# A change to a kernel

A Trainium2 kernel in raw Bass. Each change is traced through the code before it is run; then its result is given, and at the end why.

## The inputs

From the reference program:

~~~python
kernel_name = 'mk_vit_tower_postln_d2_tok_img1024_r4_d6d796'
~~~

The reference program's inputs, by name, type and shape:

~~~text
x: float32 [16, 96, 96, 3]
L0_tok_W_proj: float32 [256, 768]
L0_tok_b_proj: float32 [256]
L0_tok_pos_emb: float32 [36, 256]
L0_attn_Wq: float32 [256, 256]
L0_attn_Wk: float32 [64, 256]
L0_attn_Wv: float32 [64, 256]
L0_attn_W1: float32 [1024, 256]
L0_attn_W2: float32 [256, 1024]
L0_ffn_fast_b: float32 [16, 16]
L0_ffn_w_fc: float32 [1024, 256]
L0_ffn_w_proj: float32 [256, 1024]
L0_ffn_u: float32 [1024, 16]
L0_ffn_v: float32 [16, 256]
L0_ffn_gate: float32 []
L1_attn_Wqkv: float32 [256, 768]
L1_attn_Wout: float32 [256, 256]
L1_ffn_ln_w: float32 [256]
L1_ffn_ln_b: float32 [256]
L1_ffn_router_w: float32 [256, 8]
L1_ffn_gate_w: float32 [8, 256, 512]
L1_ffn_up_w: float32 [8, 256, 512]
L1_ffn_down_w: float32 [8, 512, 256]
L1_ffn_sh_gate: float32 [256, 512]
L1_ffn_sh_up: float32 [256, 512]
L1_ffn_sh_down: float32 [512, 256]
~~~

## The kernel

This version passes the check below. Parts that the changes do not touch are left out, as marked.

~~~python
from contextlib import ExitStack
import numpy as np
import concourse.bass as bass
from concourse import mybir
ALU = mybir.AluOpType
ACT = mybir.ActivationFunctionType
F32 = mybir.dt.float32
F32R = mybir.dt.float32r
BF16 = mybir.dt.bfloat16
I32 = mybir.dt.int32
AX = mybir.AxisListType
P = 128
IMAGES = 16
SEQ = 36
TOK = IMAGES * SEQ
HALF = TOK // 2
PAD = 608
D = 256
DC = D // P
PATCH = 768
PC = PATCH // P
HID = 1024
HC = HID // P
HD = 16
KVW = 4 * HD
# ... lines 26 to 29 left out
EXPERTS = 8
INNER = 512
IC = INNER // P
# ... lines 33 to 35 left out
SLOTS = EXPERTS
STEPS = TOK // PART - 1
assert SLOTS * PART >= TOK - PART
SETS = 4
# ... lines 40 to 44 left out
CONST = {}
# ... lines 46 to 51 left out
def program(nc, patches, w_patch, patch_bias, pos, qkv0, w1, w2, w_fc, w_proj, u, v, fast_b, gate, qkv1, w_out,
            ln_w, ln_b, ln_w_row, ln_b_row, router, experts, shared, consts, out):
    ctx = ExitStack()
    with ctx:
        def sb(name, shape, dt=F32):
            return ctx.enter_context(nc.sbuf_tensor(name, shape, dt))
        def sem(name):
            return ctx.enter_context(nc.semaphore(name))
# ... lines 60 to 74 left out
        pat_sb = under(6, 0, PC, TOK)
# ... lines 76 to 80 left out
        w1_sb = nc.alloc_sbuf_tensor_at("w1_sb", [P, DC, HID], F32, offset=next_place())
# ... lines 82 to 90 left out
        wo_sb = sb("wo_sb", [P, DC, D])
# ... lines 92 to 99 left out
        late = sb("late", [P, 4096])
        osb = late[:, 1536:2560].rearrange("p (n r d) -> p n r d", n=2, r=2)
# ... lines 102 to 105 left out
        oT = sb("oT", [P, DC, TOK])
# ... lines 107 to 125 left out
        t1 = oT[0:RANK, 0, :]
# ... lines 127 to 132 left out
        ident, ones = const("ident"), const("ones")
# ... lines 134 to 136 left out
        smax, srec = sm(32), sm(32)
# ... lines 138 to 146 left out
        yrow = late[:, NT * D:NT * D + SLOTS * D].rearrange("p (a b) -> p a b", a=SLOTS)
        empty = late[:, NT * D + NT * ROW:NT * D + NT * ROW + ROW]
        sflat = soft[:, :, :, :].rearrange("p a b c -> p (a b c)")
        slot_x = sflat[:, 0:SLOTS * ROW].rearrange("p (a b) -> p a b", a=SLOTS)
        xsT = sflat[:, SLOTS * ROW:SLOTS * ROW + 2 * DC * SLOT].rearrange("p (n c t) -> p n c t", n=2, c=DC)
        shmid = big[:, 0:IC * TOK].rearrange("p (a b) -> p a b", a=IC)
        _b = IC * TOK
        mids = big[:, _b:_b + 2 * INNER].rearrange("p (n a) -> p n a", n=2)
        hmT = oT[:, :, :].rearrange("p a b -> p (a b)")[:, 0:2 * INNER].rearrange("p (n c t) -> p n c t", n=2, c=IC)
        lg, gt8, ohot, tmp8 = sm(48), sm(48), sm(48), sm(48)
        half, q4, ratio, here1, here2, ids8 = sm(TH), sm(TH), sm(NT), sm(NT), sm(NT), sm(SLOTS)
# ... lines 158 to 160 left out
        eslot = sm(SLOTS)
        ystats, ymv, yrstd = sm(6), sm(2 * SLOTS), sm(SLOTS)
        posi = sb("posi", [P, NT], I32)
        eint = sb("eint", [P, SLOTS], I32)
        wk = sb("wk", [P, SLOTS * EXPERTS])
        yidx = sb("yidx", [P, SLOTS], I32)
        bidx = sb("bidx", [P, SLOTS], I32)
        ps = ctx.enter_context(nc.psum_tensor("ps", [P, 8, 512], F32))
# ... lines 169 to 175 stand in the diff
        dve_step = sem("dve_step")
        embedded = sem("embedded")
        h_ready = sem("h_ready")
        pads_zero = sem("pads_zero")
        qk_done = sem("qk_done")
        w_grouped = sem("w_grouped")
# ... lines 182 to 188 left out
        k_ready = sem("k_ready")
        k_ready2 = sem("k_ready2")
        s_done = sem("s_done")
        s_sub = sem("s_sub")
        s_exp = sem("s_exp")
        ring_full = sem("ring_full")
# ... lines 195 to 200 stand in the diff
        hi_ready = sem("hi_ready")
        sq_ready = sem("sq_ready")
        x_hi_ready = sem("x_hi_ready")
        x_lo_ready = sem("x_lo_ready")
        t_hi_ready = sem("t_hi_ready")
        t_lo_ready = sem("t_lo_ready")
# ... lines 207 to 209 left out
        mid_ready = sem("mid_ready")
        down_done = sem("down_done")
# ... lines 212 to 241 left out
        slot_ld = [sem(f"slot_ld{s}") for s in range(SLOTS)]
        xs_done, xs_out = sem("xs_done"), sem("xs_out")
        gu_done, th_done, mids_ready = sem("gu_done"), sem("th_done"), sem("mids_ready")
        gated = sem("gated")
        hmT_done, hmT_out = sem("hmT_done"), sem("hmT_out")
# ... lines 247 to 250 left out
        base_ld = [sem(f"base_ld{s}") for s in range(SLOTS)]
# ... lines 252 to 261 left out
        def model(n, H):
            return 4 + 2 * H if n < 2 else 6 * H
        def normed(n, H):
            return 4 + 2 * H if n < 2 else 2 + 2 * H
        def shared_bank(t):
            return (2, 4, 6, 3, 5, 7)[t]
        def up_bank(i, g):
            return (4 if i == 1 else 6 if i % 2 else 0) + g
        def third(H, m):
# ... lines 271 to 276 stand in the diff
            return 3 if n < 2 else 4
        def raw_at(n):
            return 3 * n if n < 2 else 6 + 4 * (n - 2)
        def raw_bank(n, i):
            return (5 + i) if n == 1 else i
        block = ctx.enter_context(nc.Block())
# ... lines 283 to 285 left out
        ring = {}
        for _layer in range(2):
            _steps = [("v", _layer, _s) for _s in range(SETS if _layer else 1)]
            for _s in range(SETS):
                _n = SETS * _layer + _s
# ... lines 291 to 293 left out
            _steps.append(("o", SETS * _layer + SETS - 1))
            for _step in _steps:
                ring[_step] = len(ring)
        def ring_bank(*step):
            return 4 + ring[step] % 2
        def values_at(n):
            return ring[("v", n // SETS, n % SETS if n >= SETS else n // 2)] + 1
        def h_at(stage, H):
            return 4 * stage + 2 * H + 2
        @block.sync
        def _(sp):
            def half_images(H, j):
# ... lines 306 to 314 stand in the diff
            for j in range(3):
                half_images(1, j)
            sp.dma_start(cst[:], consts).then_inc(L["consts"], 16)
            for dst, src in ((u_sb[:], u), (v_sb[:], v), (fb_sb[:], fast_b),
                             (gate_sb[:], gate), (lnw[:], ln_w), (lnb[:], ln_b), (router_sb[:], router)):
                sp.dma_start(dst, src).then_inc(L["small"], 16)
            sp.dma_start(fc_nat, w_fc).then_inc(L["fc"], 16)
            sp.dma_start(w1_sb[:], w1).then_inc(L["w1"], 16)
            sp.wait_ge(o_done, SETS)
            sp.dma_start(w2_sb[:], w2).then_inc(L["w2"], 16)
            sp.dma_start(proj_nat, w_proj).then_inc(L["proj"], 16)
            sp.dma_start(qkv1_sb[:], qkv1).then_inc(L["qkv1"], 16)
            sp.dma_start(wo_sb[:], w_out).then_inc(L["wo"], 16)
            for e in (0, 1, None, 2, 6, 7, 3, 4, 5):
                if e is None:
                    sp.wait_ge(tern_done, 4)
                    sp.dma_start(sh[:], shared).then_inc(L["shared"], 16)
                    continue
                if e == 2:
                    sp.wait_ge(down_done, 8)
                if e == 3:
                    sp.wait_ge(o_done, 2 * SETS)
                sp.dma_start(ex[:, e * EW:(e + 1) * EW], experts[e]).then_inc(in_ex[e], 16)
            sp.wait_ge(zero_ready, 2)
            for s in range(SLOTS):
                sp.dma_start(slot_in[s * SLOT:(s + 1) * SLOT, :], empty).then_inc(slots_zero, 16)
            sp.wait_ge(scattered, 16 * NT)
            for s in range(SLOTS):
                sp.dma_start(slot_x[:, s, :], slot_in[s * SLOT:(s + 1) * SLOT, :]).then_inc(slot_ld[s], 16)
            for H in range(2):
                sp.wait_ge(base_ready, TH * H + TH)
                sp.dma_start(base_rows[H * HALF:(H + 1) * HALF, :].rearrange("(t p) d -> p t d", p=TILE),
                             tm[0:TILE, TH * H:TH * H + TH, :]).then_inc(base_out, 16)
            sp.wait_ge(y_st[0], 16 * (SLOTS // 2))
            sp.wait_ge(y_st[1], 16 * (SLOTS // 2))
        @block.gpsimd
        def _(pool):
# ... lines 352 to 360 left out
            for hh in range(2):
                nc.gpsimd.memset(v17[64 * hh:64 * hh + 64, :, :, hh:16:2, HD:HD + 1].rearrange(
                    "p q r h d -> p (q r) h d"), 1.0).then_inc(v_ones, 1)
                pool.wait_ge(v_ones, hh + 1)
            pool.wait_ge(L["consts"], 16)
            nc.gpsimd.tensor_copy(mask_bf[:, 0:P], ident).then_inc(mask_ready, 1)
# ... lines 367 to 373 left out
            pool.wait_ge(o_done, SETS)
            nc.gpsimd.memset(fb4[:, :, :], 0.0).then_inc(fb_zero, 1)
            pool.wait_ge(fb_zero, 1)
            pool.wait_ge(L["small"], 16 * 7)
            nc.gpsimd.tensor_copy(fb4[:, :, 0:RANK],
                                  fb_sb[:, :].unsqueeze(1).to_broadcast([RANK, 4, RANK])).then_inc(fb_ready, 1)
# ... lines 380 to 382 left out
            for i in range(2 * HC):
                pool.wait_ge(relu_ready, i + 1)
                if i >= 4:
                    pool.wait_ge(mid_ready, 2 * HC + i - 3)
                nc.gpsimd.tensor_tensor(squares[:, i % 4, :], relus[:, i % 4, :], relus[:, i % 4, :],
                                        ALU.mult).then_inc(sq_ready, 1)
            rsqrt(2)
            pool.wait_ge(up_done, 4 * HC)
            pool.wait_ge(mid_ready, 4 * HC)
            nc.gpsimd.memset(vflat[:, 0:512], 0.0).then_inc(v_again, 1)
            pool.wait_ge(v_again, 1)
            for hh in range(2):
                nc.gpsimd.memset(v17[64 * hh:64 * hh + 64, 0, 0:2, hh:16:2, HD:HD + 1], 1.0).then_inc(v_ones, 1)
                pool.wait_ge(v_ones, hh + 3)
            rsqrt(3)
            pool.wait_ge(down_done, 8)
# ... lines 399 to 412 left out
            pool.wait_ge(o_done, 2 * SETS)
# ... lines 414 to 416 left out
            pool.wait_ge(ring_full, ring[("o", 2 * SETS - 1)] + 1)
# ... lines 418 to 422 left out
            pool.wait_ge(slots_zero, 16 * SLOTS)
# ... lines 424 to 432 left out
            pool.wait_ge(slots_zero, 16 * SLOTS)
# ... lines 434 to 446 left out
        def _(act):
# ... lines 448 to 453 left out
            def v_in_grouped(H):
                if H == 0:
                    act.wait_ge(v_ones, 2)
                act.wait_ge(ring_full, ring[("v", 0, H)] + 1)
# ... lines 458 to 464 left out
                last.then_inc(ring_free, 1)
            def v_in(s):
                if s == 0:
                    act.wait_ge(v_ones, 4)
                act.wait_ge(ring_full, ring[("v", 1, s)] + 1)
# ... lines 470 to 475 left out
                last.then_inc(ring_free, 1)
            def softmax_exp(n):
                for h in range(2):
                    act.wait_ge(s_sub, 2 * n + h + 1)
                    x = soft[:, n % 2, 16 * h:16 * h + 16, 0:SEQ]
                    nc.scalar.activation(x, x, ACT.Exp).then_inc(s_exp, 1)
            def weights_in(n):
                for r in range(4):
                    act.wait_ge(ring_full, ring[("p", n, r)] + 1)
# ... lines 485 to 487 left out
                    nc.scalar.activation(pT[:, 4 * r:4 * r + 4, :, :], src, ACT.Copy).then_inc(ring_free, 1)
            def heads_out(n):
                s = n % SETS
                act.wait_ge(ring_full, ring[("o", n)] + 1)
                nc.scalar.activation(oT[:, :, s * 4 * SEQ:(s + 1) * 4 * SEQ].rearrange("p c (b i) -> p c b i", i=SEQ),
                                     bank(ring_bank("o", n)).rearrange("p (c b i) -> p c b i", c=DC, b=4)[:, :, :, 0:SEQ],
                                     ACT.Copy).then_inc(ring_free, 1)
# ... lines 495 to 499 left out
            def first_tanh(i):
                act.wait_ge(up_done, i + 1)
# ... lines 502 to 537 left out
            for k in range(PC):
                act.dma_start(wp_sb[:, k, :], w_patch[:, k, :]).then_inc(L[f"wp{k}"], 16)
            act.dma_start(qkv0_sb, qkv0).then_inc(L["qkv0"], 16)
            act.wait_ge(L["qkv0"], 16)
            for i, at in enumerate((0, 32, D)):
                src = qkv0_sb[:, :, at - at % D:at - at % D + D].rearrange("p k (g h) -> p k g h", g=4)
                nc.scalar.activation(qk0_sb[:, :, i * P:(i + 1) * P].rearrange("p k (g h) -> p k g h", g=4),
                                     src[:, :, :, at % D:at % D + 32], ACT.Copy).then_inc(w_grouped, 1)
# ... lines 546 to 551 left out
            def ternary_out(r):
# ... lines 553 to 557 left out
                nc.scalar.activation(dst, bank(r % 4), ACT.Copy).then_inc(tern_out, 1)
            def x_high(H):
                for m in range(2):
                    act.wait_ge(fm_done, 2 * H + m + 1)
                    nc.scalar.activation(x_hi[:, m, cols(H)], ps[:, 4 + 2 * H + m, 0:HALF],
                                         ACT.Copy).then_inc(x_hi_ready, 1)
            for r in range(2):
                act.wait_ge(u_done, r + 1)
                nc.scalar.activation(uT[:, r * 512:(r + 1) * 512], bank(r), ACT.Copy).then_inc(u_out, 1)
# ... lines 567 to 571 left out
            def low_rank(H):
                act.wait_ge(t_done, 2 * H + 1)
                nc.scalar.activation(t1[:, cols(H)], ps[0:RANK, 4 + 2 * H, 0:HALF], ACT.Copy).then_inc(t1_ready, 1)
            def high_part(H):
                act.wait_ge(t_done, 2 * H + 2)
                nc.scalar.activation(t4[:, cols(H)], ps[:, 5 + 2 * H, 0:HALF], ACT.Copy).then_inc(t_hi_ready, 1)
# ... lines 578 to 580 left out
            for i in range(2 * HC):
                act.wait_ge(up_done, 2 * HC + i + 1)
# ... lines 583 to 587 left out
                nc.scalar.activation(r_hi[:, i % HC, cols(i // HC)], relus[:, i % 4, :],
# ... lines 589 to 594 left out
            heads_out(2 * SETS - 1)
            def shared_tanh(i):
                act.wait_ge(up_done, 4 * HC + 2 * i + 1)
                nc.scalar.activation(shmid[:, i % IC, cols(i // IC)], ps[:, up_bank(i, 0), 0:HALF], ACT.Tanh,
                                     scale=0.5).then_inc(sh_act, 1)
            def experts_rows(pair):
                act.wait_ge(xe_done, pair + 1)
                for t in (2 * pair, 2 * pair + 1):
                    nc.scalar.activation(xe[0:TILE, t, 0:D], ps[0:TILE, xe_bank(t), (t % 2) * D:(t % 2) * D + D],
                                         ACT.Copy, scale=score[0:TILE, t:t + 1]).then_inc(xe_ready, 1)
# ... lines 605 to 611 left out
            for i in range(2, 2 * IC):
                shared_tanh(i)
            def tokens_out(s):
# ... lines 615 to 617 left out
                nc.scalar.activation(xsT[:, s % 2, :, :], bank(0)[:, 0:2 * SLOT].rearrange("p (c t) -> p c t", c=DC),
                                     ACT.Copy).then_inc(xs_out, 1)
            def gate_tanh(s):
                act.wait_ge(gu_done, s + 1)
                if s >= 2:
                    act.wait_ge(hmT_done, s - 1)
                nc.scalar.activation(mids[:, s % 2, :], bank(1 + 2 * (s % 2)), ACT.Tanh, scale=0.5).then_inc(th_done, 1)
            tokens_out(0)
# ... lines 626 to 636 stand in the diff
                    tokens_out(s + 2)
        @block.vector
        def _(dve):
            chain = [0]
            def link(ins):
                chain[0] += 1
                ins.then_inc(dve_step, 1)
                dve.wait_ge(dve_step, chain[0])
            V = nc.vector
            def embedding(H, m):
                dve.wait_ge(embedded, 2 * H + m + 1)
                V.scalar_tensor_tensor(
                    hT[:, m, cols(H)].rearrange("p (b t) -> p b t", t=SEQ),
                    ps[:, 4 + 2 * H + m, 0:HALF].rearrange("p (b t) -> p b t", t=SEQ), pbias[:, m:m + 1],
                    pos_sb[:, m, :].unsqueeze(1).to_broadcast([P, 8, SEQ]), ALU.add, ALU.add).then_inc(h_ready, 1)
            V.memset(blank[:], 0.0).then_inc(blank_zero, 1)
            dve.wait_ge(L["bias"], 32)
            embedding(0, 0)
            embedding(0, 1)
            def ternary_scale(nat, half, nhalf, scale, name):
                dve.wait_ge(L[name], 16)
                link(V.tensor_reduce(scale, nat, AX.X, ALU.add, apply_absolute_value=True))
                link(V.tensor_scalar(scale, scale, 1.0 / nat.shape[2], 1e-5, ALU.mult, ALU.max))
                V.tensor_scalar(half, scale, 0.5, None, ALU.mult)
                link(V.tensor_scalar(nhalf, scale, -0.5, None, ALU.mult))
            def ternary(nat, half, nhalf, b, scratch_read):
                n = nat.shape[2]
                at = (b % 2) * n if n < HID else 0
                scratch = below[:, at:at + n]
# ... lines 666 to 671 left out
            def rope_swap(n):
# ... lines 673 to 677 left out
                V.stream_shuffle(swp[:, 0:w], raws[n % 2][:, 0:w],
                                 [(i // HD) * HD + (i + HD // 2) % HD for i in range(32)]).then_inc(swapped, 1)
            def rope_sin(n):
                dve.wait_ge(swapped, n + 1)
                dve.wait_ge(L["consts"], 16)
                a = chunks_of(n) * 8
                s4 = swp[:, 0:a * SEQ].rearrange("p (a t) -> p a t", t=SEQ)
                V.tensor_tensor(s4, s4, const("sin").unsqueeze(1).to_broadcast([P, a, SEQ]),
                                ALU.mult).then_inc(sin_done, 1)
            def rope_cos(n):
                a = chunks_of(n) * 8
                r4 = raws[n % 2][:, 0:a * SEQ].rearrange("p (a t) -> p a t", t=SEQ)
                V.tensor_tensor(r4, r4, const("cos").unsqueeze(1).to_broadcast([P, a, SEQ]),
                                ALU.mult).then_inc(cos_done, 1)
            def rope_add(n):
# ... lines 693 to 697 left out
                V.tensor_tensor(k, k, swp[:, 2 * HALF:w], ALU.add).then_inc(k_roped, 1)
                if n == 2:
                    dve.wait_ge(down_done, 8)
                V.tensor_tensor(qT[:, :, cols(n % 2)], raw[:, 0:2 * HALF].rearrange("p (a t) -> p a t", a=2),
                                swp[:, 0:2 * HALF].rearrange("p (a t) -> p a t", a=2), ALU.add).then_inc(roped, 1)
                dve.wait_ge(k_roped, n + 1)
            def rope_k(layer, H):
                c = DC if layer else 1
                V.tensor_scalar(k2[:, 0:c, 0, cols(H)], keys(layer, H), const("odd")[:, 0:1], None,
                                ALU.mult).then_inc(k_ready, 1)
            def scores_max(n):
# ... lines 709 to 711 left out
                if n >= 2:
                    dve.wait_ge(ring_full, ring[("p", n - 2, 3)] + 1)
                if n == 0:
                    dve.wait_ge(vb_zero, 2)
                for h in range(2):
                    part = slice(16 * h, 16 * h + 16)
                    V.tensor_tensor(soft[:, n % 2, part, 0:SEQ].rearrange("p (g h) j -> p g h j", g=2),
                                    ps[:, 2 * h:2 * h + 2, 0:8 * SEQ].rearrange("p g (h j) -> p g h j", j=SEQ),
                                    smax[:, part].rearrange("p (g h) -> p g h", g=2).unsqueeze(3).to_broadcast(
                                        [P, 2, 8, SEQ]), ALU.subtract).then_inc(s_sub, 1)
            def scores_norm(n):
                o17 = ps[:, 6:8, 0:16 * (HD + 1)].rearrange("p r (h d) -> p r h d", d=HD + 1)
                dve.wait_ge(o_done, n + 1)
# ... lines 725 to 733 stand in the diff
                rope_sin(n)
                if layer == 0:
                    embedding(1, 0)
                rope_cos(n)
                rope_add(n)
                rope_k(layer, 0)
# ... lines 740 to 773 left out
            def first_gate(i):
                dve.wait_ge(up_act, i + 1)
                m = mid[:, i % HC, cols(i // HC)]
                V.scalar_tensor_tensor(m, m, 1.0, ps[:, i % 4, 0:HALF], ALU.add, ALU.mult).then_inc(mid_ready, 1)
            def residual(n, H, scale=None):
                for m in range(2):
                    dve.wait_ge(down_done, 4 * n + 2 * H + m + 1)
                    s = 1.0 if scale is None else scale(m)
                    V.scalar_tensor_tensor(xT[:, m, cols(H)], ps[:, model(n, H) + m, 0:HALF], s, hT[:, m, cols(H)],
                                           ALU.mult, ALU.add).then_inc(x_ready, 1)
            def moments(src, n, twice=False):
# ... lines 785 to 793 left out
                V.tensor_scalar(veps[0:TILE, :], mv[0:TILE, 1:2 * TH:2], EPS, None, ALU.add).then_inc(var_ready, 1)
# ... lines 795 to 812 left out
            def moments_twice(H):
# ... lines 814 to 821 left out
                V.scalar_tensor_tensor(q4[0:TILE, :], veps2[0:TILE, :], 4.0, veps[0:TILE, :], ALU.mult,
                                       ALU.mult).then_inc(q4_ready, 1)
            def norm_twice(H):
                dve.wait_ge(o_done, 2 * SETS)
# ... lines 826 to 830 left out
            def feature_major(n, H):
                for m in range(2):
                    dve.wait_ge(fm_done, 4 * n + 2 * H + m + 1)
                    V.tensor_copy(hT[:, m, cols(H)], ps[:, 4 + 2 * H + m, 0:HALF]).then_inc(h_ready, 1)
            def x_low(H):
                for m in range(2):
                    dve.wait_ge(x_hi_ready, 2 * H + m + 1)
                    V.tensor_tensor(x_lo[:, m, cols(H)], ps[:, 4 + 2 * H + m, 0:HALF],
                                    x_hi[:, m, cols(H)].bitcast(F32), ALU.subtract).then_inc(x_lo_ready, 1)
# ... lines 840 to 845 left out
            def square_low(i):
# ... lines 847 to 849 left out
                V.tensor_tensor(r_lo[r], squares[:, i % 4, :], r_hi[r].bitcast(F32),
                                ALU.subtract).then_inc(mid_ready, 1)
            attention(0)
            dve.wait_ge(L["small"], 16 * 7)
# ... lines 854 to 865 left out
            whole = u_sb[:, :, :].unsqueeze(2).to_broadcast(B4)
            u_hi, u_lo = u4[:, :, 0:2, 0:RANK].bitcast(F32R), u4[:, :, 2:4, 0:RANK].bitcast(F32R)
            link(V.tensor_copy(u_hi, whole))
            V.tensor_tensor(u_lo, whole, u4[:, :, 0:2, 0:RANK], ALU.subtract).then_inc(u_ready, 1)
# ... lines 870 to 892 left out
            def shared_gate(i):
# ... lines 894 to 896 left out
                dve.wait_ge(up_done, 4 * HC + 2 * i + 2)
                V.scalar_tensor_tensor(m, m, 0.5, ps[:, up_bank(i, 1), 0:HALF], ALU.mult,
                                       ALU.mult).then_inc(mid_ready, 1)
            def experts_input(H):
                for m in range(2):
                    dve.wait_ge(fm_done, 8 + 2 * H + m + 1)
                    V.tensor_scalar(hT[:, m, cols(H)], ps[:, third(H, m), 0:HALF], lnw[:, m:m + 1],
                                    lnb[:, m:m + 1], ALU.mult, ALU.add).then_inc(h_ready, 1)
# ... lines 905 to 928 left out
            V.tensor_scalar(score[0:TILE, :], score[0:TILE, :], 1.0, 0.5, ALU.add, ALU.mult).then_inc(score_ready, 1)
# ... lines 930 to 946 left out
            link(V.tensor_tensor(w6, rank[0:TILE, :].unsqueeze(2).to_broadcast([TILE, NT, STEPS]),
                                 const("steps")[0:TILE, :].unsqueeze(1).to_broadcast([TILE, NT, STEPS]), ALU.is_ge))
            V.tensor_tensor(here1[0:TILE, :], here1[0:TILE, :], rank[0:TILE, :], ALU.add)
            link(V.tensor_reduce(npart[0:TILE, :], w6, AX.X, ALU.add))
            V.scalar_tensor_tensor(first[0:TILE, :], first[0:TILE, :], float(SLOT), here2[0:TILE, :], ALU.mult,
                                   ALU.subtract)
            link(V.scalar_tensor_tensor(posf[0:TILE, :], npart[0:TILE, :], float(PART), here1[0:TILE, :], ALU.mult,
                                        ALU.add))
            link(V.scalar_tensor_tensor(first[0:TILE, :], npart[0:TILE, :], 1.0, first[0:TILE, :], ALU.min, ALU.mult))
            V.tensor_tensor(posi[0:TILE, :], posf[0:TILE, :], first[0:TILE, :], ALU.add).then_inc(pos_ready, 1)
            link(V.tensor_tensor(send, sstart, nslot, ALU.add))
            ws = wk[:, :].rearrange("p (s e) -> p s e", e=EXPERTS)
            link(V.tensor_tensor(ws, const("slot").unsqueeze(2).to_broadcast([P, SLOTS, EXPERTS]),
                                 send.unsqueeze(1).to_broadcast([P, SLOTS, EXPERTS]), ALU.is_ge))
            link(V.tensor_reduce(eslot, ws, AX.X, ALU.add))
            V.tensor_scalar(eint[:, :], eslot, float(EXPERTS - 1), None, ALU.min).then_inc(pos_ready, 1)
            for i in range(2, 2 * IC):
                shared_gate(i)
            def base(t):
                dve.wait_ge(shdown_done, t + 1)
                V.scalar_tensor_tensor(tm[0:TILE, t, :], xn[0:TILE, t, :], ratio[0:TILE, t:t + 1],
                                       ps[0:TILE, shared_bank(t), 0:D], ALU.mult, ALU.add).then_inc(base_ready, 1)
# ... lines 969 to 971 left out
            def slot_rows():
                for s in range(SLOTS):
                    dve.wait_ge(slot_ld[s], 16)
                back = slot_x[:, :, D:ROW].rearrange("p s o -> p (s o)")
                link(V.scalar_tensor_tensor(ids8, back, float(TOK), const("slot"), ALU.is_ge, ALU.mult))
                V.tensor_scalar(bidx[:, :], back, float(TOK - 1), None, ALU.min)
                V.scalar_tensor_tensor(yidx[:, :], ids8, float(SLOT), back, ALU.mult,
                                       ALU.add).then_inc(yidx_ready, 1)
            def slot_norm(s):
# ... lines 981 to 983 left out
                V.tensor_tensor(y, bank(6)[:, 0:D], y, ALU.add).then_inc(y_sum, 1)
# ... lines 985 to 987 left out
                var = ymv[:, 2 * s + 1:2 * s + 2]
                V.tensor_scalar(var, var, EPS, None, ALU.add).then_inc(y_var, 1)
                dve.wait_ge(y_rstd, s + 1)
                V.tensor_scalar(y, y, ymv[:, 2 * s:2 * s + 1], yrstd[:, s:s + 1], ALU.subtract,
                                ALU.mult).then_inc(y_fin, 1)
            slot_rows()
# ... lines 994 to 1002 stand in the diff
        @block.tensor
        def _(pe):
# ... lines 1005 to 1011 stand in the diff
                    last.then_inc(embedded, 1)
            def keep_warm(n, into):
# ... lines 1014 to 1020 stand in the diff
            for k in range(2):
                embed(1, 0, k)
            def second_half():
                for k in range(2, PC):
                    embed(1, 0, k)
                for k in range(PC):
                    embed(1, 1, k)
            def projections(layer, H, w, stage):
# ... lines 1029 to 1034 left out
                for i in range(chunks_of(n)):
                    for k in range(DC):
                        last = mm(ps[:, raw_bank(n, i), 0:HALF], w[:, k, i * P:(i + 1) * P], hT[:, k, cols(H)],
                                  start=(k == 0), stop=(k == DC - 1))
                    last.then_inc(qk_done, 1)
            def grouped_values(w, H):
                into = ring_place("v", 0, H)
                for b in range(8 * H, 8 * H + 8):
                    at = (b // 2 - 4 * H) * KVW
                    for k in range(DC):
                        last = mm(ps[64 * (b % 2):64 * (b % 2) + SEQ, into, at:at + KVW],
# ... lines 1046 to 1048 left out
            def ring_place(*step):
                if ring[step] >= 2:
                    pe.wait_ge(ring_free, ring[step] - 1)
                return ring_bank(*step)
            def set_values(s):
                into = ring_place("v", 1, s)
                for r in range(2):
                    for q in range(2):
                        b = 4 * s + 2 * r + q
                        for k in range(DC):
                            last = mm(ps[64 * q:64 * q + SEQ, into, r * D:(r + 1) * D],
                                      hT[:, k, SEQ * b:SEQ * b + SEQ], qkv1_sb[:, k, 2 * D:3 * D],
                                      start=(k == 0), stop=(k == DC - 1))
# ... lines 1062 to 1070 stand in the diff
                    for c in range(DC):
                        for q in range(2):
                            b = 4 * s + 2 * r + q
                            at = (2 * r + c) * 2 * SEQ
                            for g in range(4):
                                rows = slice(32 * g, 32 * g + 32)
                                last = mm(ps[64 * q:64 * q + SEQ, g, at:at + 2 * SEQ],
                                          qT[rows, c, SEQ * b:SEQ * b + SEQ],
                                          k2[rows, c if n >= SETS else 0, :, SEQ * b:SEQ * b + SEQ],
                                          start=False, stop=(r == 1 and c == 1))
                last.then_inc(s_done, 1)
            def weights(n):
                for r in range(4):
                    into = bank(ring_place("p", n, r))
                    pe.wait_ge(s_exp, 2 * n + 1 + r // 2)
                    for j in range(4):
                        t = 4 * r + j
                        last = tr(into[:, j * P:(j + 1) * P],
                                  soft[:, n % 2, 2 * t:2 * t + 2, :].rearrange("p a b -> p (a b)"), ident)
# ... lines 1090 to 1102 stand in the diff
                                at = (2 * t + q) * SEQ
                                last = mm(ps[64 * q:64 * q + 64, 6 + r, h * (HD + 1):(h + 2) * (HD + 1)],
                                          pflat[:, at:at + 64], v17[:, q, 2 * s + r, h:h + 2, :],
# ... lines 1106 to 1114 stand in the diff
                last.then_inc(ring_full, 1)
            def attention(layer, w, stage, between, before_last, in_last=None):
                n0 = SETS * layer
                projections(layer, 0, w, stage)
                if layer == 0:
                    grouped_values(qkv0_sb, 0)
                between()
# ... lines 1122 to 1161 left out
            def down(n, H, w, src, depth, wait, chunks=(0, 1)):
                for m in chunks:
                    for k in range(depth):
                        if m == 0:
                            wait(k)
                        last = mm(ps[:, model(n, H) + m, 0:HALF], w[:, k, m * P:(m + 1) * P], src[:, k, cols(H)],
                                  start=(k == 0), stop=(k == depth - 1))
                    last.then_inc(down_done, 1)
            def token_major(n, H):
                pe.wait_ge(x_ready, 4 * n + 2 * H + 2)
                for t in range(TH):
                    for m in range(2):
                        at = (t % 2) * D + m * P
                        last = tr(ps[0:TILE, model(n, H) + t // 2, at:at + P],
                                  xT[:, m, H * HALF + t * TILE:H * HALF + (t + 1) * TILE], ident)
                last.then_inc(tm_done, 1)
            def back(n, H, src):
                for m in range(2):
                    for t in range(TH):
                        last = tr(ps[:, third(H, m) if n == 2 else normed(n, H) + m, t * TILE:(t + 1) * TILE],
                                  src[0:TILE, TH * H + t, m * P:(m + 1) * P], ident[0:TILE, 0:TILE])
                    last.then_inc(fm_done, 1)
            pe.wait_ge(L["qkv0"], 16)
            def first_up(i):
                H, m = i // HC, i % HC
                if i >= 4:
                    pe.wait_ge(mid_ready, i - 3)
                for k in range(DC):
                    last = mm(ps[:, i % 4, 0:HALF], w1_sb[:, k, m * P:(m + 1) * P], oT[:, k, cols(H)],
                              start=(k == 0), stop=(k == DC - 1))
                last.then_inc(up_done, 1)
            def first_chunks():
                pe.wait_ge(L["w1"], 16)
                pe.wait_ge(ring_free, ring[("o", 1)] + 1)
                pe.wait_ge(s_sub, 2 * SETS)
                for i in range(4):
                    first_up(i)
            attention(0, qk0_sb, 0, second_half, first_chunks)
# ... lines 1200 to 1207 stand in the diff
            down(0, 1, w2_sb, mid, HC, lambda k: pe.wait_ge(mid_ready, HC + k + 1), chunks=(0,))
            token_major(0, 0)
            down(0, 1, w2_sb, mid, HC, lambda k: None, chunks=(1,))
            pe.wait_ge(u_ready, 1)
            for r in range(2):
                for j in range(4):
                    last = tr(bank(r)[:, j * P:(j + 1) * P], u4[:, 4 * r + j, :, :].rearrange("p g r -> p (g r)"),
                              ident)
                last.then_inc(u_done, 1)
            def transpose_ternary(r):
# ... lines 1218 to 1222 left out
                for j in range(4):
# ... lines 1224 to 1229 left out
                    last = tr(ps[:, r % 4, j * P:(j + 1) * P], src, ident)
# ... lines 1231 to 1238 left out
            def low_rank(H):
                pe.wait_ge(h_ready, h_at(1, H))
                pe.wait_ge(x_lo_ready, 2 * H + 2)
                for k in range(DC):
                    last = mm(ps[0:RANK, 4 + 2 * H, 0:HALF], v_sb[:, k, :], hT[:, k, cols(H)], start=(k == 0),
                              stop=(k == 1))
                last.then_inc(t_done, 1)
            def mixed(H):
                pe.wait_ge(fb_ready, 1)
                pe.wait_ge(t1_ready, H + 1)
                mm(ps[:, 5 + 2 * H, 0:HALF], fb4[:, :, :].rearrange("p g r -> p (g r)"), t1[:, cols(H)], start=True,
# ... lines 1250 to 1260 left out
            def u_part(i):
                m, H = i % HC, i // HC
                pe.wait_ge(t_lo_ready, 2 * H + 2)
                mm(ps[:, i % 4, 0:HALF], uT[:, m * P:(m + 1) * P], t4[:, cols(H)], start=False,
                   stop=True).then_inc(up_done, 1)
            def down_part(H, k):
                pe.wait_ge(mid_ready, (2 + H) * HC + k + 1)
                for m in range(DC):
                    for x in (r_hi, r_lo):
                        last = mm(ps[:, 4 + 2 * H + m, 0:HALF], projT[:, k, m * P:(m + 1) * P], x[:, k, cols(H)],
                                  start=(k == 0 and x is r_hi), stop=(k == HC - 1 and x is r_lo))
                    if k == HC - 1:
                        last.then_inc(down_done, 1)
# ... lines 1274 to 1305 left out
                back(1, 1, tm)
            pe.wait_ge(L["qkv1"], 16)
            def first_half_out():
                pe.wait_ge(L["wo"], 16)
                pe.wait_ge(ring_free, ring[("o", SETS + 1)] + 1)
                pe.wait_ge(s_sub, 4 * SETS)
# ... lines 1312 to 1319 stand in the diff
            def shared_up(i):
                H, m = i // IC, i % IC
                pe.wait_ge(h_ready, h_at(3, H))
                if i >= 2:
                    pe.wait_ge(mid_ready, 4 * HC + i - 1)
                for g, at in ((0, GATE0), (1, UP0)):
                    for k in range(DC):
                        last = mm(ps[:, up_bank(i, g), 0:HALF],
                                  sh[:, at + k * INNER + m * P:at + k * INNER + (m + 1) * P], hT[:, k, cols(H)],
                                  start=(k == 0), stop=(k == DC - 1))
                    last.then_inc(up_done, 1)
            def shared_down(t):
                for k in range(IC):
                    last = mm(ps[0:TILE, shared_bank(t), 0:D], shmid[:, k, t * TILE:(t + 1) * TILE],
                              sh[:, DOWN0 + k * D:DOWN0 + (k + 1) * D], start=(k == 0), stop=(k == IC - 1))
                last.then_inc(shdown_done, 1)
            def route(H):
                pe.wait_ge(h_ready, h_at(3, H))
                for t in range(TH * H, TH * H + TH):
                    for k in range(DC):
                        last = mm(ps[0:TILE, 3, t * EXPERTS:(t + 1) * EXPERTS], hT[:, k, t * TILE:(t + 1) * TILE],
                                  router_sb[:, k, :], start=(k == 0), stop=(k == DC - 1))
                last.then_inc(route_done, 1)
            def rows_back(pair):
                for t in (2 * pair, 2 * pair + 1):
                    for m in range(DC):
                        at = (t % 2) * D + m * P
                        last = tr(ps[0:TILE, xe_bank(t), at:at + P], hT[:, m, t * TILE:(t + 1) * TILE], ident)
                last.then_inc(xe_done, 1)
            route(0)
            pe.wait_ge(L["shared"], 16)
# ... lines 1351 to 1357 left out
            pe.wait_ge(mid_ready, 4 * HC + 2)
            rows_back(1)
            pe.wait_ge(ohot_ready, 1)
            for e in range(NT):
                mm(ps[:, 5, NT * EXPERTS:(NT + 1) * EXPERTS], ones[0:TILE, :], ohot[0:TILE, e * EXPERTS:(e + 1) * EXPERTS],
                   start=(e == 0), stop=(e == NT - 1))
            mm(ps[0:TILE, 5, 0:NT * EXPERTS], const("tri")[0:TILE, :], ohot[0:TILE, :], start=True, stop=False)
            for d in range(1, NT):
                last = mm(ps[0:TILE, 5, d * EXPERTS:NT * EXPERTS], ones[0:TILE, 0:TILE],
# ... lines 1367 to 1369 left out
            for i in range(3, 2 * IC):
                shared_up(i)
            pe.wait_ge(xe_ready, NT)
            pe.wait_ge(mid_ready, 4 * HC + IC)
# ... lines 1374 to 1376 left out
            pe.wait_ge(mid_ready, 4 * HC + 2 * IC)
# ... lines 1378 to 1381 left out
            expert = [None] * SLOTS
            def slot_tokens(s):
                pe.wait_ge(slot_ld[s], 16)
                if s:
                    pe.wait_ge(xs_out, s)
                for c in range(DC):
                    last = tr(bank(0)[:, c * P:(c + 1) * P], slot_x[:, s, c * P:(c + 1) * P], ident)
                last.then_inc(xs_done, 1)
            def slot_up(s, part):
                steps = [(g, at, k) for g, at in ((0, GATE0), (1, UP0)) for k in range(DC)]
                if part == 0:
                    expert[s] = pe.value_load(eint[0:1, s:s + 1], min_val=0, max_val=EXPERTS - 1)
                    pe.wait_ge(xs_out, s + 1)
                    if s >= 2:
                        pe.wait_ge(mids_ready, s - 1)
# ... lines 1397 to 1399 left out
                for g, at, k in steps:
                    into, begin = bank(1 + 2 * (s % 2) + g), at + k * INNER
                    mm(into[0:PART, :], xsT[:, s % 2, k, 0:PART], ex[:, bass.ds(expert[s] * EW + begin, INNER)],
                       start=(k == 0), stop=(k == DC - 1))
                    last = mm(into[PART:SLOT, :], xsT[:, s % 2, k, PART:SLOT],
                              ex[:, s * EW + begin:s * EW + begin + INNER], start=(k == 0), stop=(k == DC - 1))
# ... lines 1406 to 1422 stand in the diff
                    last = mm(bank(6)[PART:SLOT, 0:D], hmT[:, s % 2, k, PART:SLOT],
                              ex[:, s * EW + begin:s * EW + begin + D], start=(k == 0), stop=(k == IC - 1))
                last.then_inc(y_done, 1)
# ... lines 1426 to 1435 stand in the diff
                slot_middle(s)
                if s + 1 < SLOTS:
                    slot_up(s + 1, 1)
                if s + 2 < SLOTS:
                    slot_tokens(s + 2)
                slot_down(s)
def chunked(w):
    return np.ascontiguousarray(w.reshape(w.shape[0] // P, P, w.shape[1]).transpose(1, 0, 2))
def constants():
    c = np.zeros((P, CONSTS), np.float32)
    def put(name, a):
        at, n = CONST[name]
        c[:, at:at + n] = a
    p = np.arange(P)[:, None]
    freq = (np.float32(1.0) / np.float32(10000.0) ** (np.arange(0, HD, 2, dtype=np.float32) / np.float32(HD)))
    ang = np.arange(SEQ, dtype=np.float32)[None, :] * freq[p[:, 0] % (HD // 2)][:, None]
    put("ident", np.eye(P))
    put("cos", np.cos(ang))
    put("sin", np.sin(ang) * np.where(p % HD < HD // 2, -1.0, 1.0))
    put("odd", (p // HD % 2 == np.arange(2)[None, :]))
# ... lines 1456 to 1460 left out
    put("slot", np.arange(SLOTS)[None, :])
# ... lines 1462 to 1464 left out
def kernel(x, L0_tok_W_proj, L0_tok_b_proj, L0_tok_pos_emb, L0_attn_Wq, L0_attn_Wk, L0_attn_Wv, L0_attn_W1,
# ... lines 1466 to 1472 left out
    def heads(w):
        return np.repeat(a(w).reshape(4, HD, D), 4, axis=0).reshape(D, D).T
# ... lines 1475 to 1477 left out
    rows = {
        "patches": ims,
# ... lines 1480 to 1513 left out
~~~

## The check

Each version is built for the chip and then run in the instruction-level simulator with its race detector on. The run must end, and the outputs must be finite and agree with the reference within bounds. A version can fail by a data race, a semaphore race, a deadlock, NaN or inf, wrong values, a read of memory that it has not written, or a refusal by the build. The simulator fills memory that was never written with NaN and refuses most reads of bytes that still belong to an earlier tile. The race detector takes semaphore waits and drains, with what follows from them, as order. Queue order serves between TensorE's matmuls and transposes, except in the row-tile case below; on another engine it does not order a compute instruction's write after an earlier compute instruction's read, whatever the distance. It also counts as data races, when nothing orders them, two engines on one PSUM bank and 32-partition quadrant, reads included; two matmuls from different row tiles of one tiling mode into one bank and quadrant; and two Pool instructions in which different Q7 cores both read or both write the same 16 partitions, the cores being counted from each operand's start partition. A wait on an engine's compute instruction covers its earlier compute instructions. Most reads of SBUF or PSUM bytes last written under another tensor's name are refused, padding included.

## Change 1, to the kernel above

~~~diff
--- before.py
+++ after.py
@@ -169,7 +169,7 @@
         def bank(i):
             return ps[:, i, :]
         L = {n: sem("in_" + n) for n in (
-            "patches0", "patches1", "patches2", "patches3", "patches4", "patches5", "patches6", "wp0", "wp1", "wp2",
+            "patches0", "patches1", "patches2", "patches3", "patches4", "patches5", "wp0", "wp1", "wp2",
             "wp3", "wp4", "wp5", "bias", "small", "consts", "qkv0",
             "w1", "w2", "fc", "proj", "qkv1", "wo", "shared")}
         in_ex = [sem(f"in_ex{e}") for e in range(EXPERTS)]
@@ -195,6 +195,7 @@
         ring_free = sem("ring_free")
         o_done = sem("o_done")
         o_norm = sem("o_norm")
+        o_half = sem("o_half")
         up_done = sem("up_done")
         up_act = sem("up_act")
         relu_ready = sem("relu_ready")
@@ -271,6 +272,10 @@
             return 2 + m if H == 0 else (2, 6)[m]
         def xe_bank(t):
             return (2, 4, 3)[t // 2]
+        def halves(s):
+            return 2 if s == SLOTS - 1 else 1
+        def middle_bank(part):
+            return 0 if part else 5
         def cols(H):
             return slice(H * HALF, (H + 1) * HALF)
         def chunks_of(n):
@@ -306,9 +311,7 @@
                 sp.dma_start(pat_sb[:, 2 * j:2 * j + 2, cols(H)],
                              patches[2 * j:2 * j + 2, :, cols(H)].rearrange("k p t -> p k t")
                              ).then_inc(L[f"patches{3 * H + j}"], 16)
-            for c in range(2):
-                sp.dma_start(pat_sb[:, c, cols(0)], patches[c, :, cols(0)]).then_inc(L["patches6" if c else "patches0"], 16)
-            for j in range(1, 3):
+            for j in range(3):
                 half_images(0, j)
             sp.dma_start(pbias[:], patch_bias).then_inc(L["bias"], 16)
             sp.dma_start(pos_sb[:], pos).then_inc(L["bias"], 16)
@@ -626,11 +629,14 @@
             gate_tanh(0)
             tokens_out(1)
             for s in range(SLOTS):
-                act.wait_ge(hmT_done, s + 1)
                 if s >= 2:
                     act.wait_ge(y_done, s - 1)
-                nc.scalar.activation(hmT[:, s % 2, :, :], bank(5).rearrange("p (c t) -> p c t", c=IC),
-                                     ACT.Copy).then_inc(hmT_out, 1)
+                n = IC // halves(s)
+                for part in range(halves(s)):
+                    act.wait_ge(hmT_done, s + part + 1)
+                    nc.scalar.activation(hmT[:, s % 2, part * n:(part + 1) * n, :],
+                                         bank(middle_bank(part))[:, 0:n * P].rearrange("p (c t) -> p c t", c=n),
+                                         ACT.Copy).then_inc(hmT_out, 1)
                 if s + 1 < SLOTS:
                     gate_tanh(s + 1)
                 if s + 2 < SLOTS:
@@ -725,9 +731,13 @@
                 link(V.reciprocal(srec.rearrange("p (r h) -> p r h", r=2).unsqueeze(3), o17[:, :, :, HD:HD + 1]))
                 if n >= 2:
                     dve.wait_ge(ring_full, ring[("o", n - 2)] + 1)
-                V.tensor_tensor(osb[:, n % 2, :, :].rearrange("p r (h d) -> p r h d", d=HD), o17[:, :, :, 0:HD],
-                                srec.rearrange("p (r h) -> p r h", r=2).unsqueeze(3).to_broadcast([P, 2, 16, HD]),
-                                ALU.mult).then_inc(o_norm, 1)
+                whole = srec.rearrange("p (r h) -> p r h", r=2).unsqueeze(3).to_broadcast([P, 2, 16, HD])
+                into = osb[:, n % 2, :, :].rearrange("p r (h d) -> p r h d", d=HD)
+                if n == 2 * SETS - 1:
+                    V.tensor_tensor(into[:, 0], o17[:, 0, :, 0:HD], whole[:, 0], ALU.mult).then_inc(o_half, 1)
+                    V.tensor_tensor(into[:, 1], o17[:, 1, :, 0:HD], whole[:, 1], ALU.mult).then_inc(o_norm, 1)
+                else:
+                    V.tensor_tensor(into, o17[:, :, :, 0:HD], whole, ALU.mult).then_inc(o_norm, 1)
             def attention(layer):
                 n, n0 = 2 * layer, SETS * layer
                 rope_swap(n)
@@ -994,9 +1004,13 @@
             for s in range(SLOTS):
                 dve.wait_ge(th_done, s + 1)
                 h = mids[:, s % 2, :]
-                V.scalar_tensor_tensor(h, h, 1.0, bank(1 + 2 * (s % 2)), ALU.add, ALU.mult).then_inc(gated, 1)
-                dve.wait_ge(gated, s + 1)
-                V.scalar_tensor_tensor(h, h, 0.5, bank(2 + 2 * (s % 2)), ALU.mult, ALU.mult).then_inc(mids_ready, 1)
+                for part in range(halves(s)):
+                    at = slice(part * INNER // halves(s), (part + 1) * INNER // halves(s))
+                    V.scalar_tensor_tensor(h[:, at], h[:, at], 1.0, bank(1 + 2 * (s % 2))[:, at], ALU.add,
+                                           ALU.mult).then_inc(gated, 1)
+                    dve.wait_ge(gated, s + part + 1)
+                    V.scalar_tensor_tensor(h[:, at], h[:, at], 0.5, bank(2 + 2 * (s % 2))[:, at], ALU.mult,
+                                           ALU.mult).then_inc(mids_ready, 1)
                 if s:
                     slot_norm(s - 1)
             slot_norm(SLOTS - 1)
@@ -1005,7 +1019,7 @@
             mm, tr = nc.tensor.matmul, nc.tensor.transpose
             def embed(H, m, k):
                 pe.wait_ge(L[f"wp{k}"], 16)
-                pe.wait_ge(L["patches6" if H == 0 and k == 1 else f"patches{3 * H + k // 2}"], 16)
+                pe.wait_ge(L[f"patches{3 * H + k // 2}"], 16)
                 last = mm(ps[:, 4 + 2 * H + m, 0:HALF], wp_sb[:, k, m * P:(m + 1) * P], pat_sb[:, k, cols(H)],
                           start=(k == 0), stop=(k == PC - 1))
                 if k == PC - 1:
@@ -1014,7 +1028,7 @@
                 for j in range(n):
                     mm(bank(into), blank[:, 0:P], blank[:], start=True, stop=True)
             pe.wait_ge(blank_zero, 1)
-            keep_warm(7, 0)
+            keep_warm(8, 0)
             for k in range(PC):
                 for m in range(DC):
                     embed(0, m, k)
@@ -1062,9 +1076,9 @@
                 last.then_inc(ring_full, 1)
             def scores(n):
                 s = n % SETS
-                if n % SETS:
-                    pe.wait_ge(s_sub, 2 * n)
                 for g in range(4):
+                    if n % SETS and g % 2 == 0:
+                        pe.wait_ge(s_sub, 2 * n - 1 + g // 2)
                     mm(ps[:, g, 0:8 * SEQ], mask_bf[:, 0:P],
                        mask_bf[:, P:P + SEQ].unsqueeze(1).to_broadcast([P, 8, SEQ]), start=True, stop=False)
                 for r in range(2):
@@ -1090,13 +1104,15 @@
                     last.then_inc(ring_full, 1)
             def values(n):
                 s = n % SETS
-                pe.wait_ge(ring_free, max(ring[("p", n, 3)] + 1, values_at(n)))
                 pe.wait_ge(p_pad, 1)
                 if n:
                     pe.wait_ge(o_norm, n)
-                for r in range(2):
-                    for c in range(DC):
-                        for g in range(4):
+                pe.wait_ge(ring_free, max(ring[("p", n, 0)] + 1, values_at(n)))
+                for g in range(4):
+                    for r in range(2):
+                        for c in range(DC):
+                            if r and c and g < 3:
+                                pe.wait_ge(ring_free, ring[("p", n, g + 1)] + 1)
                             t = 4 * g + 2 * r + c
                             h = 8 * c + 2 * g if n >= SETS else 4 * g + 2 * c
                             for q in range(2):
@@ -1106,9 +1122,12 @@
                                           start=True, stop=True)
                 last.then_inc(o_done, 1)
             def heads(n):
-                pe.wait_ge(o_norm, n + 1)
                 into = bank(ring_place("o", n))
                 for r in range(2):
+                    if n == 2 * SETS - 1 and r == 0:
+                        pe.wait_ge(o_half, 1)
+                    else:
+                        pe.wait_ge(o_norm, n + 1)
                     for c in range(DC):
                         at = c * 2 * P + r * P
                         last = tr(into[:, at:at + P], osb[:, n % 2, r, c * P:(c + 1) * P], ident)
@@ -1200,8 +1219,16 @@
             for i in range(4, HC):
                 first_up(i)
             heads(SETS - 1)
-            pe.wait_ge(ring_free, ring[("o", SETS - 1)] + 1)
-            for i in range(HC, 2 * HC):
+            pe.wait_ge(mid_ready, HC - 2)
+            for s in range(2, SETS):
+                pe.wait_ge(ring_free, ring[("o", s)] + 1)
+                for m in range(2):
+                    for k in range(DC):
+                        last = mm(ps[:, m, (s - 2) * 4 * SEQ:(s - 1) * 4 * SEQ], w1_sb[:, k, m * P:(m + 1) * P],
+                                  oT[:, k, s * 4 * SEQ:(s + 1) * 4 * SEQ], start=(k == 0), stop=(k == DC - 1))
+                    if s == SETS - 1:
+                        last.then_inc(up_done, 1)
+            for i in range(HC + 2, 2 * HC):
                 first_up(i)
             pe.wait_ge(L["w2"], 16)
             down(0, 0, w2_sb, mid, HC, lambda k: pe.wait_ge(mid_ready, k + 1))
@@ -1312,8 +1339,15 @@
                 down(2, 0, wo_sb, oT, DC, lambda k: None)
             attention(1, qkv1_sb, 2, second_half_back, first_half_out, lambda: token_major(2, 0))
             heads(2 * SETS - 1)
-            pe.wait_ge(ring_free, ring[("o", 2 * SETS - 1)] + 1)
-            down(2, 1, wo_sb, oT, DC, lambda k: None)
+            for s in range(2, SETS):
+                pe.wait_ge(ring_free, ring[("o", SETS + s)] + 1)
+                of = slice((s - 2) * 4 * SEQ, (s - 1) * 4 * SEQ)
+                for m in range(DC):
+                    for k in range(DC):
+                        last = mm(ps[:, model(2, 1) + m, of], wo_sb[:, k, m * P:(m + 1) * P],
+                                  oT[:, k, s * 4 * SEQ:(s + 1) * 4 * SEQ], start=(k == 0), stop=(k == DC - 1))
+                    if s == SETS - 1:
+                        last.then_inc(down_done, 1)
             pe.wait_ge(xn_ready, 1)
             back(2, 0, xn)
             token_major(2, 1)
@@ -1406,17 +1440,21 @@
                 if part:
                     last.then_inc(gu_done, 1)
             def slot_middle(s):
-                pe.wait_ge(mids_ready, s + 1)
                 if s:
                     pe.wait_ge(hmT_out, s)
-                for c in range(IC):
-                    last = tr(bank(5)[:, c * P:(c + 1) * P], mids[:, s % 2, c * P:(c + 1) * P], ident)
-                last.then_inc(hmT_done, 1)
+                n = IC // halves(s)
+                for part in range(halves(s)):
+                    pe.wait_ge(mids_ready, s + part + 1)
+                    for c in range(n):
+                        at = (part * n + c) * P
+                        last = tr(bank(middle_bank(part))[:, c * P:(c + 1) * P], mids[:, s % 2, at:at + P], ident)
+                    last.then_inc(hmT_done, 1)
             def slot_down(s):
-                pe.wait_ge(hmT_out, s + 1)
                 if s:
                     pe.wait_ge(y_sum, s)
                 for k in range(IC):
+                    if k % (IC // halves(s)) == 0:
+                        pe.wait_ge(hmT_out, s + 1 + k // (IC // halves(s)))
                     begin = DOWN0 + k * D
                     mm(bank(6)[0:PART, 0:D], hmT[:, s % 2, k, 0:PART], ex[:, bass.ds(expert[s] * EW + begin, D)],
                        start=(k == 0), stop=(k == IC - 1))
@@ -1426,10 +1464,10 @@
             slot_tokens(0)
             shared_down(NT - 1)
             pe.wait_ge(base_ready, NT - 2)
+            slot_tokens(1)
             slot_up(0, 0)
             slot_up(0, 1)
             pe.wait_ge(base_ready, NT)
-            slot_tokens(1)
             for s in range(SLOTS):
                 if s + 1 < SLOTS:
                     slot_up(s + 1, 0)
~~~

### Trace

1. The hunks, in order.
 - Semaphore "patches6" goes; `o_half` comes. `halves(s)` is 2 for s=7, else 1; `middle_bank` gives bank 5 or 0.
 - sync: the split first patch load becomes `half_images(0, 0)`.
 - scalar: hmT copies in `halves(s)` parts, with the y_done wait first.
 - vector: the last `scores_norm` in two instructions (osb, banks 6 and 7, o_half, o_norm); slot gating in parts (mids, gated, mids_ready).
 - tensor: embed's wait; `keep_warm(8, 0)`; score waits per bank pair; values reordered with waits per group; heads' wait per r; first_up(8) and (9) written out by set; down(2,1) by set; slot_middle and slot_down in parts; slot_tokens(1) earlier.

2. Patches. `half_images(0, j)` increments patches0..2 by 16 each, and H=1 uses patches3..5. embed(0,m,1) waits `patches{0+1//2}` = patches0, whose one DMA now carries chunks 0 and 1. Each semaphore has one DMA, so 16 means that all its data landed. The eighth warm matmul writes bank 0 from `blank`, behind the existing `blank_zero` wait. Closed.

3. Scores. Could a mask matmul hit a bank that DVE still reads? For n=1, g=0 waits s_sub 1 and g=2 waits s_sub 2. The subtract h reads `ps[:, 2 * h:2 * h + 2, ...]`, so s_sub 2(n-1)+1 = 2n-1 frees banks 0 and 1, and 2n frees banks 2 and 3. Any maximum for set n-1 precedes those subtracts on DVE, because they read smax, so it is covered too. For n=7 the values are 13 and 14. While h=1 reads banks 2 and 3, PE touches only 0 and 1. The score matmuls proper come after both waits. Closed by `2 * n - 1 + g // 2`.

4. Values, pT reads. ACT copy r writes `pT[:, 4 * r:4 * r + 4, :, :]`, and t=4g+2r+c lies in 4g..4g+3, so group g needs copy g. But `pflat[:, at:at + 64]` reads 64 columns where a block holds 36. Does it run into the next copy's bytes? For t=4g+3, q=1, at=(8g+7)·36, and the read reaches (8g+8)·36+28: the first 28 columns of group g+1. For t=4g+3, q=0 it ends inside block 8g+7. Only r=c=1 crosses, and there the code does `pe.wait_ge(ring_free, ring[("p", n, g + 1)] + 1)` before either q. With g=0 that is copy 1; with g=2, copy 3; with g=3 the overrun is the pad, behind `p_pad`. The later wait also licenses the next group. ring_free counts ACT copies in ring order. The first wait takes the maximum with `values_at(n)`, so v17 is present. Closed.

5. Values, PSUM. Every matmul has start and stop both True, into disjoint columns h·17..(h+2)·17 of bank 6+r. The Trainium skill's PSUM page says that a starting matmul clears bits and not data, and nothing accumulates here, so order is free. K is all 128 rows throughout, so no different row tiles arise. `o_norm, n` still precedes the first write. The last matmul in program order increments o_done, and matmuls complete in order.

6. Last scores_norm and heads. For n=7, `into[:, 0]`, `o17[:, 0, :, 0:HD]` and `whole[:, 0]` are each [128,16,16]; one input is PSUM, the other SBUF srec, which is legal. o_norm still gains one per n: 8 after n=7. heads(7) reads osb r=0 after o_half 1 and r=1 after o_norm 8. While DVE reads bank 7, the r=0 transposes write `ring_bank`, which is 4 or 5. The wait moved after `ring_place`, but every read of osb still has a wait ahead. For n=3, both r wait o_norm 4. ring_full comes after r=1, so later users of the osb bytes in `late` remain ordered. Closed.

7. First MLP by set. The originals were i=8 and 9: banks 0 and 1, waits mid_ready 5 and 6. Now `pe.wait_ge(mid_ready, HC - 2)` is 6, covering the gates of i=4 and i=5, which last read banks 0 and 1. Set 2 reads oT columns 288..432 into columns 0..144; set 3 reads 432..576 into 144..288. Does set 3's start=True spoil set 2? It clears the bank's bits after set 2's k=1 has finished accumulating; data stay, and no set 2 matmul follows. up_done rises at s=3 for m=0 and then m=1: 9, 10. `range(HC + 2, 2 * HC)` continues at i=10 in bank 2 with mid_ready 7.

8. Could the earlier mid_ready 6 wait deadlock? It needs up_done up to 6, posted by first_up before heads(3), and heads(3) itself is already issued. ACT lines 502–537 are left out, but neither heads_out(3) nor first_tanh(≤5) needs a PE instruction behind this wait. Closed.

9. down(2,1) by set. model(2,1)=6, so banks 6 and 7. Waiting only for ring o6 before the first write raises the question whether scores_norm(7) still reads them. heads(7) precedes on PE and waited o_norm 8, whose instruction is the later of the two. oT set 6 is guarded by its own ring_free and set 7 by the next. Starts are sequential, as in step 7. down_done gains two at s=3, reaching 11 and 12, which `residual` expects.

10. Last slot, s=7. DVE part 0 takes columns 0:256, gated 8 and mids_ready 8; part 1 takes 256:512, gated 9 and mids_ready 9. PE waits mids_ready 8, transposes two chunks into bank 5, hmT_done 8; then mids_ready 9, two into bank 0, hmT_done 9. ACT waits 8 and 9, writes hmT chunks 0:2 and 2:4, hmT_out 8 and 9. slot_down waits at k=0 for 8 and at k=2 for 9. For s=6 each count is 7. gate_tanh's wait hmT_done s-1 and slot_up's wait mids_ready s-1 never exceed 6, so the extra increments cannot meet them early.

11. Bank conflicts at s=7. ACT may read bank 5 while PE writes bank 0. Was bank 0 free? Its last reader is tokens_out(7), and `pe.wait_ge(xs_out, s + 1)` in slot_up(7,0) waited for 8 one iteration earlier. DVE part 1 reads banks 3 and 4, which PE no longer writes. slot_down(7) waits y_sum 7 from slot_norm(6), which DVE issues after both parts; neither part depends on slot_down(7), so no cycle. ACT's y_done 6 comes from slot_down(5), already issued. Closed.

12. slot_tokens(1) moved up. It waits slot_ld[1] and xs_out 1; tokens_out(0) needs only xs_done 1, from slot_tokens(0), and ACT issues it before gate_tanh(0). gate_tanh(0) then needs slot_up(0,1), next on PE. Bank 0 is rewritten after xs_out 1. The jumped `base_ready, NT` wait guards shared banks 5 and 7, which neither slot_tokens(1) nor slot_up(0) (banks 1, 2) touches; it still precedes the loop that writes 5. tokens_out's own waits (615–617) are left out and unchanged.

13. Weighing. No race, lost count or cycle was found. The riskiest access is the 64-wide pT read crossing into the next ACT copy, closed by the `r and c and g < 3` wait; next is bank 0 as the second half's transpose target, closed by xs_out 8. The hidden lines concern unchanged waits. The forecast is a pass.

Verdict before the run: it passes the check (chance of passing: 91 in 100).

### Result

The version passed the check. It also gave the right result on a Trainium2 chip.

## Why change 1 passed

A near version failed with a data race:

~~~text
RaceCondition: Single-core race (core 0)
READ(late) without proper synchronization with prior op WRITE(late) which is Activation instruction #26, but this READ is only synchronized with Activation instructions through #25.
Prior Instruction I-376 : ACT Activation wait:S[ring_full]>=4 out=[dt.float32@late_set+3136:[[4096, 128], [1, 288]]] in=[dt.float32@ps_set+2560:[[4096, 128], [64, 8], [1, 36]], 0, 1, 0] func=ActivationFunctionType.Copy  update:S[ring_free]++1
[cut]
~~~

From that version to this one:

~~~diff
--- before.py
+++ after.py
@@ -1108,8 +1108,10 @@
                 if n:
                     pe.wait_ge(o_norm, n)
+                pe.wait_ge(ring_free, max(ring[("p", n, 0)] + 1, values_at(n)))
                 for g in range(4):
-                    pe.wait_ge(ring_free, max(ring[("p", n, g)] + 1, values_at(n)))
                     for r in range(2):
                         for c in range(DC):
+                            if r and c and g < 3:
+                                pe.wait_ge(ring_free, ring[("p", n, g + 1)] + 1)
                             t = 4 * g + 2 * r + c
                             h = 8 * c + 2 * g if n >= SETS else 4 * g + 2 * c
~~~

The easiest place to break is the regrouped `values(n)`. `pflat[:, at:at + 64]` reads 64 columns where one block holds 36, so t=4g+3 with q=1 runs 28 columns into the block written by copy g+1. By the code, r=c=1 first does `pe.wait_ge(ring_free, ring[("p", n, g + 1)] + 1)`.

The near version waited only for copy g. The message's write covers 288 columns (8 blocks of 36) of `late` and comes from `ps` offset 2560, which is bank 5. Its wait `ring_full>=4` means ring step 3, likely ("p", 0, 2) if `("v", 0, 0)` opens the ring and the p steps follow. The reader is not named. It is likely the group g=1 matmul, t=7, q=1, ordered only through copy 1 (#25), while copy 2 is #26.

Group 0's spill into copy 1 was likely covered already. With that numbering, `ring_place("p", 0, 3)` waits `ring_free` 3, and so for copy 1. The spill of g=2 into copy 3 had no such cover. For g=3 the spill lies past the last copy, behind `p_pad`.

The deciding rule is in the check: order between engines comes from semaphore waits and drains, with what follows from them. The spilled columns give output rows 36 to 63 of each 64, which `heads_out` drops with `0:SEQ`. What the race would do on a chip was not run.

The trace in hindsight. The forecast was right. Step 4 decided it: it found the 64-wide read, computed the 28 spilled columns and named the wait for copy g+1, which is exactly what the near version lacked. Recounted, the other numbers hold: s_sub 13 and 14 in step 3, up_done 9 and 10 in step 7, down_done 11 and 12 in step 9, counts 8 and 9 in step 10, and gate_tanh's and slot_up's waits of at most 6 there.

Step 3's maxima, step 4's ring order and p_pad, step 8's first_tanh and step 12's tokens_out rested partly on left-out lines; the pass settles those doubts for the simulator. The separate chip run gave the right result.

To carry over. When one wait for all copies is split into a wait per group, compute the last column each matmul really reads, padding included, and wait for the copy that writes that column, not just the group's own.
